# Rework of the last group's tail: earlier gating for the next-to-last tile, and the final tile's square, weighting, scaling and store shared among ScalarE, VectorE, GpSimd and SP

A Trainium2 kernel in raw Bass, reviewed for correctness before it was run.

## The reference

~~~python
import numpy as np
import jax
import jax.numpy as jnp
def _softmax(x, axis=-1):
    return jax.nn.softmax(x, axis=axis)
def _gelu(x):
    return jax.nn.gelu(x, approximate=True)
def _silu(x):
    return jax.nn.silu(x)
def _sigmoid(x):
    return jax.nn.sigmoid(x)
def _layernorm(x, axis=-1, eps=1e-05):
    m = jnp.mean(x, axis=axis, keepdims=True)
    v = jnp.var(x, axis=axis, keepdims=True)
    return (x - m) / jnp.sqrt(v + eps)
def _scatter_add(tgt, idx, src, axis=0):
    return tgt.at[idx].add(src)
def _segment_sum(src, seg, n):
    return jax.ops.segment_sum(src, seg, n)
kernel_name = 'mk_xattn_seq_d1_seqx_r4_bf79f8'
def setup_inputs(seed: int=0):
    np.random.seed(seed)
    _w = jnp.asarray
    def _rec_inputs():
        import jax
        import jax.numpy as jnp
        _rk = jax.random.key(seed)
        x = -0.000125 + 0.9999 * jax.random.normal(jax.random.fold_in(_rk, 1), (32, 112, 512), jnp.float32)
        _lenS = 112 - jax.random.randint(jax.random.fold_in(_rk, 7), (32,), 0, max(1, 112 // 4) + 1, jnp.int32)
        _lenS2 = 375 - jax.random.randint(jax.random.fold_in(_rk, 8), (32,), 0, max(1, 375 // 4) + 1, jnp.int32)
        _ctx_1024P = jax.random.normal(jax.random.fold_in(_rk, 11), (32, 16, 256), jnp.float32)
        _ctx_1024c = jax.random.dirichlet(jax.random.fold_in(_rk, 511), 0.3 * jnp.ones((16,), jnp.float32), (32, 375))
        _ctx_1024t = jnp.einsum('bsk,bkd->bsd', _ctx_1024c, _ctx_1024P)
        _ctx_1024t = _ctx_1024t * jax.lax.rsqrt(jnp.mean(jnp.square(_ctx_1024t)) + 1e-12) * 0.953939
        ctx_1024 = 4.13588e-05 + 0.999923 * (_ctx_1024t + 0.3 * jax.random.normal(jax.random.fold_in(_rk, 611), (32, 375, 256), jnp.float32))
        return (x, ctx_1024)
    x, ctx_1024 = _rec_inputs()
    def _L0_xattn_setup():
        import jax, jax.numpy as jnp
        import numpy as np
        EPS = 1e-06
        def _rmsnorm(x, w):
            var = jnp.mean(jnp.square(x), axis=-1, keepdims=True)
            return x * jax.lax.rsqrt(var + EPS) * w
        key = jax.random.key(seed)
        ks = jax.random.split(key, 6)
        B, N, M = (4, 1024, 512)
        d_model, memory_dim = (512, 256)
        hidden_states = jax.random.normal(ks[0], (B, N, d_model), dtype=jnp.float32)
        memory = jax.random.normal(ks[1], (B, M, memory_dim), dtype=jnp.float32)
        W_mem = jax.random.normal(ks[2], (d_model, memory_dim), dtype=jnp.float32) / np.sqrt(memory_dim)
        W_gate = jax.random.normal(ks[3], (d_model, 2 * d_model), dtype=jnp.float32) / np.sqrt(2 * d_model)
        b_gate = jax.random.normal(ks[4], (d_model,), dtype=jnp.float32) * 0.01
        norm_w = jnp.ones((d_model,), dtype=jnp.float32)
        return {'hidden_states': hidden_states, 'memory': memory, 'W_mem': W_mem, 'W_gate': W_gate, 'b_gate': b_gate, 'norm_w': norm_w}
    _L0_xattn_all = _L0_xattn_setup()
    _L0_xattn_in = {k: v for k, v in _L0_xattn_all.items() if k in ('W_mem', 'W_gate', 'b_gate', 'norm_w')}
    del _L0_xattn_all
    return {'x': x, 'ctx_1024': ctx_1024, 'L0_xattn_W_mem': _L0_xattn_in['W_mem'], 'L0_xattn_W_gate': _L0_xattn_in['W_gate'], 'L0_xattn_b_gate': _L0_xattn_in['b_gate'], 'L0_xattn_norm_w': _L0_xattn_in['norm_w']}
def reference(x, ctx_1024, L0_xattn_W_mem, L0_xattn_W_gate, L0_xattn_b_gate, L0_xattn_norm_w):
    import jax
    import jax.numpy as jnp
    def _L0_xattn_ref(hidden_states, memory, W_mem, W_gate, b_gate, norm_w):
        import jax, jax.numpy as jnp
        import numpy as np
        EPS = 1e-06
        def _rmsnorm(x, w):
            var = jnp.mean(jnp.square(x), axis=-1, keepdims=True)
            return x * jax.lax.rsqrt(var + EPS) * w
        D = hidden_states.shape[-1]
        memory_proj = jnp.einsum('bme,de->bmd', memory, W_mem)
        scores = jnp.einsum('bnd,bmd->bnm', hidden_states, memory_proj) / jnp.sqrt(jnp.float32(D))
        attn = jax.nn.softmax(scores, axis=-1)
        memory_context = jnp.einsum('bnm,bmd->bnd', attn, memory_proj)
        gate_input = jnp.concatenate([hidden_states, memory_context], axis=-1)
        gate = jax.nn.sigmoid(jnp.einsum('bnf,df->bnd', gate_input, W_gate) + b_gate)
        fused = hidden_states + gate * memory_context
        return _rmsnorm(fused, norm_w)
    x = _L0_xattn_ref(x, ctx_1024, L0_xattn_W_mem, L0_xattn_W_gate, L0_xattn_b_gate, L0_xattn_norm_w)
    return x
_drawn_inputs = setup_inputs
def setup_inputs(seed=0):
    import zlib
    import numpy as np
    out = dict(_drawn_inputs(seed))
    spreads = {'L0_xattn_norm_w': (1.0, 0.2)}
    factors = {'L0_xattn_b_gate': 50.561}
    for name, (base, spread) in spreads.items():
        noise = np.random.default_rng([zlib.crc32(name.encode()), seed]).standard_normal(out[name].shape)
        drawn = base * np.exp(spread * noise) if base else spread * noise
        out[name] = jnp.asarray(drawn.astype(out[name].dtype))
    for name, factor in factors.items():
        out[name] = (out[name] * factor).astype(out[name].dtype)
    return out
~~~

## The kernel before

This version passed the check below.

Parts that the change does not touch are left out, as marked.

~~~python
from contextlib import ExitStack
import concourse.bass as bass
from concourse import mybir
F32 = mybir.dt.float32
F32R = mybir.dt.float32r
ACT = mybir.ActivationFunctionType
ALU = mybir.AluOpType
AX = mybir.AxisListType
P = 128
BATCHES, ROWS, D = 32, 112, 512
KEYS, E = 375, 256
EPS = 1e-6
GROUP = 8
GROUPS = BATCHES // GROUP
COLS = GROUP * ROWS
TILES = COLS // P
DC, EC = D // P, E // P
KC = -(-KEYS // P)
KPAD = KC * P
KEVEN = KEYS + KEYS % 2
MEMT, MEM = EC * KEVEN, KC * E
UNITS = [(0, 256), (256, 320), (576, 320)]
PIECES = len(UNITS) * EC
WARM_UP = 8
SPLIT_AT = (4, 6, 7)
ALL = slice(0, D)
HALVES = [slice(0, D // 2), slice(D // 2, D)]
X_SLOTS = 4
# ... lines 29 to 34 left out
LAST_SLOT = (TILES - 1) % 2
def x_slot_use(g, t):
    slot = t % X_SLOTS
    a_group = len(range(slot, TILES, X_SLOTS))
    return a_group * g + t // X_SLOTS + 1
def y_slot_use(g, t):
    a_group = len(range(t % 2, TILES, 2))
    return a_group * g + t // 2
def build_gated_cross_attention(nc, x_d, xT_d, mems_d, first_d, wmT_d, wgT_d, b_d, nw_d, out_d):
    ctx = ExitStack()
    with ctx:
        def sb(name, shape, dt=F32):
            return ctx.enter_context(nc.sbuf_tensor(name, shape, dt))
        def pb(name, shape):
            return ctx.enter_context(nc.psum_tensor(name, shape, F32))
        def sem(name):
            return ctx.enter_context(nc.semaphore(name))
# ... lines 52 to 108 left out
        amT_ps = am_bank[:, E:E + EC * ROWS].rearrange("p (c n) -> p c n", c=EC)
        wmT_loaded, vectors_loaded = sem("wmT_loaded"), sem("vectors_loaded")
        first_loaded, wgx_loaded, wgc_loaded = sem("first_loaded"), sem("wgx_loaded"), sem("wgc_loaded")
        x0_hi_ready, x0_lo_ready = sem("x0_hi_ready"), sem("x0_lo_ready")
        x1_hi_ready, x1_lo_ready = sem("x1_hi_ready"), sem("x1_lo_ready")
        wgc_hi_ready, wgc_lo_ready = sem("wgc_hi_ready"), sem("wgc_lo_ready")
        zeros_ready = sem("zeros_ready")
        wm_hi_ready, wm_lo_ready = sem("wm_hi_ready"), sem("wm_lo_ready")
        wgx_hi_ready, wgx_lo_ready = sem("wgx_hi_ready"), sem("wgx_lo_ready")
        wmT_hi_ready, wmT_lo_ready = sem("wmT_hi_ready"), sem("wmT_lo_ready")
        wga_done, wga_hi_ready, wga_lo_ready = sem("wga_done"), sem("wga_hi_ready"), sem("wga_lo_ready")
        blank_ready, ident_ready, padding_ready = sem("blank_ready"), sem("ident_ready"), sem("padding_ready")
        constants_ready = sem("constants_ready")
        xT_loaded = [sem(f"xT_loaded{i}") for i in range(len(UNITS))]
        mems_loaded = [sem(f"mems_loaded{i}") for i in range(2)]
        x_loaded = [sem(f"x_loaded{i}") for i in range(X_SLOTS)]
        y_stored = [sem(f"y_stored{i}") for i in range(2)]
        xT_hi_ready, xT_lo_ready = sem("xT_hi_ready"), sem("xT_lo_ready")
        memT_hi_ready, memT_lo_ready = sem("memT_hi_ready"), sem("memT_lo_ready")
        mem_hi_ready, mem_lo_ready = sem("mem_hi_ready"), sem("mem_lo_ready")
        q_done, q_hi_ready, q_lo_ready = sem("q_done"), sem("q_hi_ready"), sem("q_lo_ready")
        scores_done, top_ready, shift_ready = sem("scores_done"), sem("top_ready"), sem("shift_ready")
        probs_ready, share_ready = sem("probs_ready"), sem("share_ready")
        pT_done, pT_hi_ready, pT_lo_ready = sem("pT_done"), sem("pT_hi_ready"), sem("pT_lo_ready")
        am_done, am_ready = sem("am_done"), sem("am_ready")
        amT_done, amT_hi_ready, amT_lo_ready = sem("amT_done"), sem("amT_hi_ready"), sem("amT_lo_ready")
        gate_x_done, gate_done, ctx_done = sem("gate_x_done"), sem("gate_done"), sem("ctx_done")
        z_ready, tanh_ready, u_ready, h_ready = sem("z_ready"), sem("tanh_ready"), sem("u_ready"), sem("h_ready")
        meansq_ready, guarded_ready, rstd_ready = sem("meansq_ready"), sem("guarded_ready"), sem("rstd_ready")
        y_ready = sem("y_ready")
        block = ctx.enter_context(nc.Block())
        @block.sync
        def _(sp):
            def load_xT(g, unit):
                c, n = UNITS[unit]
                sp.dma_start(xT_raw[:, DC * c:DC * (c + n)],
                             xT_d[g, :, DC * c:DC * (c + n)]).then_inc(xT_loaded[unit], 16)
            def load_memory(batch, slot):
                sp.dma_start(mems_raw[:, slot], mems_d[batch]).then_inc(mems_loaded[slot], 16)
            def load_memory_after(n, slot):
                sp.wait_ge(memT_lo_ready, n + 1)
                sp.wait_ge(mem_lo_ready, n + 1)
                load_memory(n + 2, slot)
            def load_x(tile, slot):
                sp.dma_start(x_rows[:, slot], x_d[tile]).then_inc(x_loaded[slot], 16)
            sp.dma_start(firsts[0], first_d[:, 0]).then_inc(first_loaded, 16)
            sp.dma_start(firsts[1], first_d[:, 1]).then_inc(xT_loaded[0], 16)
            load_xT(0, 1)
            sp.dma_start(wgc_raw, wgT_d[:, DC:2 * DC]).then_inc(wgc_loaded, 16)
            load_memory(0, 0)
            sp.dma_start(wgx_raw[:], wgT_d[:, 0:DC]).then_inc(wgx_loaded, 16)
            load_xT(0, 2)
            load_memory(1, 1)
            sp.wait_ge(wm_hi_ready, 2)
            sp.wait_ge(wm_lo_ready, 2)
            sp.wait_ge(x0_hi_ready, 1)
            sp.wait_ge(x0_lo_ready, 1)
            sp.wait_ge(xT_hi_ready, 1)
            sp.wait_ge(xT_lo_ready, 1)
            sp.dma_start(wmT_raw, wmT_d).then_inc(wmT_loaded, 16)
            load_memory_after(0, 0)
            sp.dma_start(b_gate[:], b_d.partition_broadcast(P)).then_inc(vectors_loaded, 16)
            sp.dma_start(norm_w[:], nw_d.partition_broadcast(P)).then_inc(vectors_loaded, 16)
            for slot in range(2):
                sp.sem_inc(y_stored[slot], 16)
            sp.wait_ge(wgx_lo_ready, DC)
            for t in range(X_SLOTS):
                load_x(t, t)
            def finish(g, t, last):
                sp.wait_ge(h_ready, TILES * g + t + 1)
                if t + X_SLOTS < TILES:
                    load_x(TILES * g + t + X_SLOTS, t % X_SLOTS)
                elif not last:
                    load_x(TILES * (g + 1) + t % X_SLOTS, t % X_SLOTS)
                sp.wait_ge(y_ready, TILES * g + t + 1)
                sp.dma_start(out_d[TILES * g + t], y[:, t % 2]).then_inc(y_stored[t % 2], 16)
            def group(g, last):
                for b in range(GROUP):
                    if not last or b + 3 < GROUP:
                        load_memory_after(GROUP * g + b + 1, (b + 1) % 2)
                    if not last and b in (1, 3, 5):
                        unit = b // 2
                        sp.wait_ge(xT_lo_ready, len(UNITS) * g + unit + 1)
                        load_xT(g + 1, unit)
                    if b >= 3:
                        finish(g, b - 3, last)
                finish(g, TILES - 2, last)
                if not last:
                    finish(g, TILES - 1, last)
            group(0, False)
            with sp.Fori(1, GROUPS - 1) as g:
                group(g, False)
            group(GROUPS - 1, True)
            for i, cols in enumerate(HALVES):
                sp.wait_ge(y_ready, TILES * GROUPS + i)
                sp.dma_start(out_d[TILES * GROUPS - 1][:, cols], y[:, LAST_SLOT, cols]).then_inc(y_stored[LAST_SLOT], 16)
            for slot in range(2):
                sp.wait_ge(y_stored[slot], 16 * (1 + y_slot_use(GROUPS, slot) + (slot == LAST_SLOT)))
        @block.tensor
        def _(pe):
            def high_lefts(out, lefts, rights, first=True):
                for i, ((l_hi, _), (r_hi, _)) in enumerate(zip(lefts, rights)):
                    pe.matmul(out, l_hi, r_hi, start=first and i == 0, stop=False)
                for (l_hi, _), (_, r_lo) in zip(lefts, rights):
                    pe.matmul(out, l_hi, r_lo, start=False, stop=False)
            def low_lefts(out, lefts, rights, last=True):
                for i, ((_, l_lo), (r_hi, _)) in enumerate(zip(lefts, rights)):
                    mm = pe.matmul(out, l_lo, r_hi, start=False, stop=last and i == len(lefts) - 1)
                return mm
            def product(out, lefts, rights, first=True, last=True):
                high_lefts(out, lefts, rights, first)
                return low_lefts(out, lefts, rights, last)
            WHOLE, OPEN, CLOSE = (0, 4), (0, 2), (2, 4)
            def chunks_of(part, n):
                return range(part[0] * n // 4, part[1] * n // 4)
            def q_piece(g, unit, half, part=WHOLE):
                n = EC * unit + half
                if half == 0 and part[0] == 0:
                    pe.wait_ge(xT_hi_ready, len(UNITS) * g + unit + 1)
                    pe.wait_ge(xT_lo_ready, len(UNITS) * g + unit + 1)
                if n >= 2 and part[0] == 0:
                    pe.wait_ge(q_lo_ready, PIECES * g + n - 1)
                c, w = UNITS[unit]
# ... lines 232 to 263 left out
            def am_turn(g, b):
# ... lines 265 to 267 left out
                mm.then_inc(amT_done, 1)
            def gate_x(g, t, part=WHOLE):
                pe.wait_ge(wgx_lo_ready, part[1] * DC // 4)
                if t == 1:
# ... lines 272 to 280 left out
            def am_columns(t, part=WHOLE):
                cols = slice(t * P, (t + 1) * P)
                return [(amT_hi[:, c, cols], amT_lo[:, c, cols]) for c in chunks_of(part, EC)]
            def gate_am(g, t):
                weights = [(wga_hi[:, c], wga_lo[:, c]) for c in range(EC)]
                pe.wait_ge(wga_lo_ready, EC)
# ... lines 287 to 289 left out
                low_lefts(gate_ps[t % 2][:], am_columns(t), weights).then_inc(gate_done, 1)
            def context(g, t, part=WHOLE, cols=ALL, bank=ctx_ps):
                pe.wait_ge(wmT_lo_ready, EC)
                if t > 0 and part[0] == 0:
                    pe.wait_ge(u_ready, TILES * g + t)
                mm = product(bank[:, cols], am_columns(t, part),
                             [(wmT_hi[:, c, cols], wmT_lo[:, c, cols]) for c in chunks_of(part, EC)],
                             part[0] == 0, part[1] == 4)
                if part[1] == 4:
                    mm.then_inc(ctx_done, 1)
            def fillers(g, b, last):
                if b == 0:
                    return ([(q_piece, 1, 1)], [(gate_x, 0, OPEN)], [(q_piece, 2, 0, OPEN)])
                if b == 1:
                    return ([(q_piece, 2, 0, CLOSE), (gate_x, 0, CLOSE)], [(gate_x, 1, OPEN)], [(q_piece, 2, 1, OPEN)])
                if b == GROUP - 1 and last:
                    return ([(gate_x, b - 1, (0, 3))], [(gate_am, b - 2)], [(context, b - 2, OPEN)])
                gates = [(q_piece, 2, 1, CLOSE), (gate_x, 1, CLOSE)] if b == 2 else [(gate_x, b - 1)]
                return (gates, [(gate_am, b - 2)], [(context, b - 2)])
            def group(g, last, first=False):
                for b in range(GROUP):
                    after_scores, after_probs, after_am = fillers(g, b, last)
                    if first and b == 0:
                        after_scores = []
                    if b > 0:
                        score(g, b)
                    for what, *which in after_scores:
                        what(g, *which)
                    probs_turn(g, b)
                    for what, *which in after_probs:
                        what(g, *which)
                    attend(g, b)
                    for what, *which in after_am:
                        what(g, *which)
                    am_turn(g, b)
                if last:
                    context(g, TILES - 2, CLOSE)
                    gate_x(g, TILES - 1, (3, 4))
                    gate_am(g, TILES - 1)
                    for cols, bank in zip(HALVES, late_ps):
                        context(g, TILES - 1, cols=cols, bank=bank)
                else:
                    q_piece(g + 1, 0, 0)
                    gate_am(g, TILES - 1)
                    context(g, TILES - 1)
                    q_piece(g + 1, 0, 1)
                    q_piece(g + 1, 1, 0)
                    score(g + 1, 0)
            def warm_up(products):
                for _ in range(products):
                    pe.matmul(score_ps[:], zeros[:, 0:P], zeros[:], start=True, stop=True)
            def q_kind(bank, unit, half, chunks, left, right):
                c, n = UNITS[unit]
                for i in chunks:
                    mm = pe.matmul(bank[:, 0:n], left[:, i, half * P:(half + 1) * P], right[:, i, c:c + n],
                                   start=left is wm_hi and right is xT_hi and i == 0,
                                   stop=right is xT_lo and i == DC - 1)
                if right is xT_lo and chunks[-1] == DC - 1:
                    mm.then_inc(q_done, 1)
            def first_q(chunks, left, right):
# ... lines 350 to 394 left out
            group(0, False, True)
            with pe.Fori(1, GROUPS - 1) as g:
                group(g, False)
            group(GROUPS - 1, True)
        @block.scalar
        def _(act):
            def high(out, in_):
                return act.activation(out, in_, ACT.Copy)
            def split_xT(g, unit):
                c, n = UNITS[unit]
                act.wait_ge(xT_loaded[unit], 16 * (g + 1))
                high(xT_hi[:, :, c:c + n], raw_of(unit)).then_inc(xT_hi_ready, 1)
            def split_memT(g, b):
                act.wait_ge(mems_loaded[b % 2], 16 * (GROUP // 2 * g + b // 2 + 1))
                high(memT_hi[:, b % 2], memT_raw[:, b % 2]).then_inc(memT_hi_ready, 1)
            def split_mem(g, b):
                act.wait_ge(mems_loaded[b % 2], 16 * (GROUP // 2 * g + b // 2 + 1))
                high(mem_hi[:, b % 2], mem_raw[:, b % 2]).then_inc(mem_hi_ready, 1)
            def q_high(g, unit, half, banks=q_ps):
                c, w = UNITS[unit]
                n = EC * unit + half
                act.wait_ge(q_done, PIECES * g + n + 1)
                high(qT_hi[:, half, c:c + w], banks[n % 2][:, 0:w]).then_inc(q_hi_ready, 1)
            def exponentials(g, b):
                act.wait_ge(shift_ready, GROUP * g + b + 1)
                act.activation(probs[:, b % 2, 0:KEYS], scores[:, 0:KEYS], ACT.Exp,
                               bias=shift[:, b % 2:b % 2 + 1], scale=D ** -0.5,
                               accum_out=total[:, b % 2:b % 2 + 1]).then_inc(probs_ready, 1)
            def square(g, t, cols=ALL, i=0):
                slot = t % 2 if cols == ALL else 2 + i
                act.wait_ge(h_ready, TILES * g + t + 1 + i)
                act.activation(squares[:, cols], h[:, t % 2, cols], ACT.Square, scale=D ** -0.5,
                               accum_out=meansq[:, slot:slot + 1]).then_inc(meansq_ready, 1)
            def tanh(g, t, cols=ALL, i=0):
                act.wait_ge(z_ready, TILES * g + t + 1 + i)
                act.activation(z[:, t % 2, cols], z[:, t % 2, cols], ACT.Tanh, scale=0.5).then_inc(tanh_ready, 1)
            half = DC // 2
            c, n = UNITS[0]
            act.wait_ge(first_loaded, 16)
            high(wm_hi[:, 0:half], wm_halves[0]).then_inc(wm_hi_ready, 1)
            high(xT_hi[:, 0:half, c:c + n], x0_halves[0]).then_inc(x0_hi_ready, 1)
            act.wait_ge(xT_loaded[0], 16)
            high(wm_hi[:, half:DC], wm_halves[1]).then_inc(wm_hi_ready, 1)
            high(xT_hi[:, half:DC, c:c + n], x0_halves[1]).then_inc(xT_hi_ready, 1)
            def wga_high(c):
                act.wait_ge(wga_done, c + 1)
                high(wga_hi[:, c], wga_ps[c][:]).then_inc(wga_hi_ready, 1)
            def wgx_high(i):
                act.wait_ge(wgx_loaded, 16)
                high(wgx_hi[:, i], wgx_raw[:, i]).then_inc(wgx_hi_ready, 1)
            def wgc_high(i):
                act.wait_ge(wgc_loaded, 16)
                high(wgc_hi[:, i], wgc_raw[:, i]).then_inc(wgc_hi_ready, 1)
            def wmT_high(c):
                act.wait_ge(wmT_loaded, 16)
                high(wmT_hi[:, c], wmT_raw[:, c]).then_inc(wmT_hi_ready, 1)
            c, n = UNITS[1]
            act.wait_ge(xT_loaded[1], 16)
            high(xT_hi[:, 0:half, c:c + n], raw_of(1, 0, half)).then_inc(x1_hi_ready, 1)
            high(xT_hi[:, half:DC, c:c + n], raw_of(1, half, DC)).then_inc(xT_hi_ready, 1)
# ... lines 455 to 466 left out
            split_xT(0, 2)
            act.wait_ge(padding_ready, 1)
            exponentials(0, 0)
            split_memT(0, 1)
            def group(g, last, first=False):
                for b in range(GROUP):
                    ahead = not last or b + 1 < GROUP
                    after = (g, b + 1) if b + 1 < GROUP else (g + 1, 0)
                    if first and b == 1:
                        wga_high(0)
                    elif b > 0 and ahead:
                        split_memT(*after)
                    if b > 0:
                        exponentials(g, b)
                    if first and b == 1:
                        wga_high(1)
                    elif b > 0 and ahead:
                        split_mem(*after)
                    if b >= 3:
                        square(g, b - 3)
                    if b in (1, 2) and not (first and b == 1):
                        q_high(g, 2, b - 1)
                    act.wait_ge(pT_done, GROUP * g + b + 1)
                    high(pT_hi[:, b % 2], probsT).then_inc(pT_hi_ready, 1)
                    if first and b == 1:
                        split_memT(*after)
                        q_high(g, 2, 0)
                        wmT_high(0)
                    if b == 0:
                        if not first:
                            split_memT(*after)
                            q_high(g, 1, 1)
                        else:
                            wgx_high(2)
                            wgx_high(3)
                        split_mem(*after)
                    if not last and b in SPLIT_AT:
                        unit = SPLIT_AT.index(b)
                        act.wait_ge(gate_x_done, TILES * g + last_tile_of(unit) + 1)
                        split_xT(g + 1, unit)
                    act.wait_ge(share_ready, GROUP * g + b + 1)
                    act.wait_ge(am_done, GROUP * g + b + 1)
                    act.activation(am[:], am_ps, ACT.Copy,
                                   scale=share[:, b % 2:b % 2 + 1]).then_inc(am_ready, 1)
                    if b >= 2:
                        tanh(g, b - 2)
                    act.wait_ge(amT_done, GROUP * g + b + 1)
                    high(amT_hi[:, :, b * ROWS:(b + 1) * ROWS], amT_ps).then_inc(amT_hi_ready, 1)
                    if first and b == 1:
                        wmT_high(1)
                        split_mem(*after)
                square(g, TILES - 2)
                if last:
                    for i, cols in enumerate(HALVES):
                        tanh(g, TILES - 1, cols, i)
                    for i, cols in enumerate(HALVES):
                        square(g, TILES - 1, cols, i)
                else:
                    q_high(g + 1, 0, 0)
                    tanh(g, TILES - 1)
                    q_high(g + 1, 0, 1)
                    square(g, TILES - 1)
                    q_high(g + 1, 1, 0)
                    exponentials(g + 1, 0)
            group(0, False, first=True)
            with act.Fori(1, GROUPS - 1) as g:
                group(g, False)
            group(GROUPS - 1, True)
        @block.vector
        def _(dve):
            def low(out, in_, high):
                return dve.tensor_tensor(out, in_, high.bitcast(F32), ALU.subtract)
            def q_low(g, unit, half, banks=q_ps):
                c, w = UNITS[unit]
# ... lines 541 to 544 left out
            def maximum(g, b):
# ... lines 546 to 548 left out
                dve.wait_ge(top_ready, GROUP * g + b + 1)
                dve.tensor_scalar(shift[:, s], top[:, s], -D ** -0.5, None, ALU.mult).then_inc(shift_ready, 1)
            def shares(g, b):
                s = slice(b % 2, b % 2 + 1)
                dve.wait_ge(probs_ready, GROUP * g + b + 1)
                dve.reciprocal(share[:, s], total[:, s]).then_inc(share_ready, 1)
            def pT_low(g, b):
                dve.wait_ge(pT_hi_ready, GROUP * g + b + 1)
                low(pT_lo[:, b % 2], probsT, pT_hi[:, b % 2]).then_inc(pT_lo_ready, 1)
            def amT_low(g, b):
                cols = slice(b * ROWS, (b + 1) * ROWS)
                dve.wait_ge(amT_hi_ready, GROUP * g + b + 1)
                low(amT_lo[:, :, cols], amT_ps, amT_hi[:, :, cols]).then_inc(amT_lo_ready, 1)
            def add_bias(g, t, cols=ALL):
                dve.wait_ge(vectors_loaded, 32)
                dve.wait_ge(gate_done, TILES * g + t + 1)
                dve.tensor_tensor(z[:, t % 2, cols], gate_ps[t % 2][:, cols], b_gate[:, cols], ALU.add).then_inc(z_ready, 1)
            def gate_context(g, t, cols=ALL, i=0, bank=ctx_ps):
                dve.wait_ge(tanh_ready, TILES * g + t + 1 + i)
                dve.wait_ge(ctx_done, TILES * g + t + 1 + i)
                dve.scalar_tensor_tensor(out=u[:, cols], in0=z[:, t % 2, cols], scalar=1.0, in1=bank[:, cols],
                                         op0=ALU.add, op1=ALU.mult).then_inc(u_ready, 1)
            def fuse(g, t, cols=ALL, i=0):
                dve.wait_ge(x_loaded[t % X_SLOTS], 16 * x_slot_use(g, t))
                dve.wait_ge(u_ready, TILES * g + t + 1 + i)
                dve.scalar_tensor_tensor(out=h[:, t % 2, cols], in0=u[:, cols], scalar=0.5,
                                         in1=x_rows[:, t % X_SLOTS, cols],
                                         op0=ALU.mult, op1=ALU.add).then_inc(h_ready, 1)
            def norm(g, t, cols=ALL):
                dve.wait_ge(rstd_ready, TILES * g + t + 1)
                dve.wait_ge(y_stored[t % 2], 16 * (y_slot_use(g, t) + 1))
                dve.scalar_tensor_tensor(out=y[:, t % 2, cols], in0=h[:, t % 2, cols],
                                         scalar=rstd[:, t % 2:t % 2 + 1], in1=norm_w[:, cols], op0=ALU.mult, op1=ALU.mult).then_inc(y_ready, 1)
            dve.memset(zeros[:], 0.0).then_inc(zeros_ready, 1)
            dve.memset(probs[:, :, KEYS:KPAD], 0.0).then_inc(padding_ready, 1)
            dve.memset(minus_half[:], -0.5).then_inc(constants_ready, 1)
            dve.memset(eps[:], EPS).then_inc(constants_ready, 1)
            half = DC // 2
            c, n = UNITS[0]
            dve.wait_ge(wm_hi_ready, 1)
            low(wm_lo[:, 0:half], wm_halves[0], wm_hi[:, 0:half]).then_inc(wm_lo_ready, 1)
            dve.wait_ge(x0_hi_ready, 1)
            low(xT_lo[:, 0:half, c:c + n], x0_halves[0], xT_hi[:, 0:half, c:c + n]).then_inc(x0_lo_ready, 1)
            dve.wait_ge(wm_hi_ready, 2)
            low(wm_lo[:, half:DC], wm_halves[1], wm_hi[:, half:DC]).then_inc(wm_lo_ready, 1)
            dve.wait_ge(xT_hi_ready, 1)
# ... lines 595 to 634 left out
            def group(g, last, first=False):
                for b in range(GROUP):
                    if b >= 3:
                        gate_context(g, b - 3)
                    if b >= 1:
                        amT_low(g, b - 1)
                    if b > 0:
                        maximum(g, b)
                    if first and b == 1:
                        wga_low(0)
                        mem_low(1)
                        wga_low(1)
                    if first and b == 2:
                        wmT_low(1)
                    if b >= 3:
                        fuse(g, b - 3)
                    shares(g, b)
                    pT_low(g, b)
                    if b == 0 and not first:
                        q_low(g, 1, 1)
                    if first and b == 0:
                        memT_low(1)
                        wgx_low(2)
                        wgx_low(3)
                    if b in (1, 2):
                        q_low(g, 2, b - 1)
                    if first and b == 1:
                        wmT_low(0)
                    if b >= 2:
                        add_bias(g, b - 2)
                    if b >= 3:
                        norm(g, b - 3)
                amT_low(g, GROUP - 1)
                gate_context(g, TILES - 2)
                fuse(g, TILES - 2)
                if last:
                    for cols in HALVES:
                        add_bias(g, TILES - 1, cols)
                    for i, cols in enumerate(HALVES):
                        gate_context(g, TILES - 1, cols, i, late_ps[i])
                    for i, cols in enumerate(HALVES):
                        fuse(g, TILES - 1, cols, i)
                    norm(g, TILES - 2)
                    for cols in HALVES:
                        norm(g, TILES - 1, cols)
                else:
                    q_low(g + 1, 0, 0)
                    add_bias(g, TILES - 1)
                    norm(g, TILES - 2)
                    gate_context(g, TILES - 1)
                    q_low(g + 1, 0, 1)
                    fuse(g, TILES - 1)
                    maximum(g + 1, 0)
                    q_low(g + 1, 1, 0)
                    norm(g, TILES - 1)
            group(0, False, first=True)
            with dve.Fori(1, GROUPS - 1) as g:
                group(g, False)
            group(GROUPS - 1, True)
        @block.gpsimd
        def _(pool):
            def low(out, in_, high):
                return pool.tensor_tensor(out, in_, high.bitcast(F32), ALU.subtract)
            def split_xT(g, unit):
                c, n = UNITS[unit]
                pool.wait_ge(xT_hi_ready, len(UNITS) * g + unit + 1)
                low(xT_lo[:, :, c:c + n], raw_of(unit), xT_hi[:, :, c:c + n]).then_inc(xT_lo_ready, 1)
            def split_memT(g, b):
                pool.wait_ge(memT_hi_ready, GROUP * g + b + 1)
                low(memT_lo[:, b % 2], memT_raw[:, b % 2], memT_hi[:, b % 2]).then_inc(memT_lo_ready, 1)
            def split_mem(g, b):
                pool.wait_ge(mem_hi_ready, GROUP * g + b + 1)
                low(mem_lo[:, b % 2], mem_raw[:, b % 2], mem_hi[:, b % 2]).then_inc(mem_lo_ready, 1)
            def inverse_rms(g, t):
                s = slice(t % 2, t % 2 + 1)
                pool.wait_ge(meansq_ready, TILES * g + t + 1)
                pool.tensor_tensor(guarded[:, s], meansq[:, s], eps[:], ALU.add).then_inc(guarded_ready, 1)
                pool.wait_ge(guarded_ready, TILES * g + t + 1)
                pool.tensor_tensor(rstd[:, s], guarded[:, s], minus_half[:], ALU.pow).then_inc(rstd_ready, 1)
            pool.memset(ident[:], 0.0).then_inc(blank_ready, 1)
            pool.wait_ge(blank_ready, 1)
            pool.affine_select(out=ident[:], in_=ident[:], compare_op=ALU.not_equal, fill=1.0, base=0,
                               pattern=[[-1, P]], channel_multiplier=1).then_inc(ident_ready, 1)
            pool.wait_ge(constants_ready, 2)
            def group(g, last, first=False):
                for b in range(GROUP):
                    ahead = (not last or b + 1 < GROUP) and not (first and b == 0)
                    if first and b == 1:
                        pool.wait_ge(memT_lo_ready, 2)
                        pool.wait_ge(mem_lo_ready, 2)
                    after = (g, b + 1) if b + 1 < GROUP else (g + 1, 0)
                    if ahead:
                        split_memT(*after)
                    if b >= 3:
                        inverse_rms(g, b - 3)
                    if ahead:
                        split_mem(*after)
                    if not last and b in SPLIT_AT:
                        split_xT(g + 1, SPLIT_AT.index(b))
                inverse_rms(g, TILES - 2)
                if not last:
                    inverse_rms(g, TILES - 1)
            group(0, False, first=True)
            with pool.Fori(1, GROUPS - 1) as g:
                group(g, False)
            group(GROUPS - 1, True)
            a, b = slice(2, 3), slice(3, 4)
            n = TILES * GROUPS
            pool.wait_ge(meansq_ready, n)
            pool.tensor_tensor(guarded[:, a], meansq[:, a], eps[:], ALU.add).then_inc(guarded_ready, 1)
            pool.wait_ge(guarded_ready, n)
            pool.wait_ge(meansq_ready, n + 1)
            pool.tensor_tensor(guarded[:, b], guarded[:, a], meansq[:, b], ALU.add).then_inc(guarded_ready, 1)
            pool.wait_ge(guarded_ready, n + 1)
            pool.tensor_tensor(rstd[:, LAST_SLOT:LAST_SLOT + 1], guarded[:, b], minus_half[:], ALU.pow).then_inc(rstd_ready, 1)
def kernel(x, ctx_1024, L0_xattn_W_mem, L0_xattn_W_gate, L0_xattn_b_gate, L0_xattn_norm_w):
    import numpy as np
    import concourse.bacc as bacc
    from concourse.bass_utils import run_bass_kernel_spmd
    x, memory, w_mem, w_gate, b_gate, norm_w = (
        np.asarray(a) for a in (x, ctx_1024, L0_xattn_W_mem, L0_xattn_W_gate, L0_xattn_b_gate, L0_xattn_norm_w))
    def chunked(a):
        *lead, rows, n = a.shape
        return np.ascontiguousarray(np.swapaxes(a.reshape(*lead, rows // P, P, n), -3, -2))
    def by_unit(a):
        blocks = [a[..., c:c + n].reshape(GROUPS, P, DC * n) for c, n in UNITS]
        return np.ascontiguousarray(np.concatenate(blocks, axis=-1))
    def padded(a, axis, size):
        width = [(0, 0)] * a.ndim
        width[axis] = (0, size - a.shape[axis])
        return np.pad(a, width)
    arrays = {
        "x": np.ascontiguousarray(x.reshape(GROUPS * TILES, P, D)),
        "xT": by_unit(chunked(np.swapaxes(x.reshape(GROUPS, COLS, D), 1, 2))),
        "mems": np.concatenate([chunked(padded(np.swapaxes(memory, 1, 2), 2, KEVEN)).reshape(BATCHES, P, MEMT),
                                chunked(padded(memory, 1, KPAD)).reshape(BATCHES, P, MEM)], axis=2),
        "first": np.concatenate([chunked(w_mem).reshape(P, 2, DC // 2 * E),
                                 by_unit(chunked(np.swapaxes(x.reshape(GROUPS, COLS, D), 1, 2)))[0, :, 0:DC * UNITS[0][1]].reshape(P, 2, -1)],
                                axis=2),
        "wmT": chunked(w_mem.T),
        "wgT": chunked(w_gate.T),
        "b": np.ascontiguousarray(b_gate),
        "nw": np.ascontiguousarray(norm_w),
    }
    nc = bacc.Bacc("TRN2", target_bir_lowering=False, num_devices=1)
    args = [nc.dram_tensor(f"in_{n}", a.shape, F32, kind="ExternalInput").ap() for n, a in arrays.items()]
    out = nc.dram_tensor("out", (GROUPS * TILES, P, D), F32, kind="ExternalOutput").ap()
# ... lines 782 to 785 left out
~~~

## The change

The change shortens the serial tail after the last batch. Tile 5's gate, context and tanh move ahead of the last attention turn, and VectorE takes over tile 5's square. For the final tile, ScalarE and VectorE each square one half while GpSimd and VectorE multiply the halves by `norm_w`, so that only a multiplication by `rstd` remains once the root is known. ScalarE then scales and stores one half, and VectorE scales the other half for SP to store.

~~~diff
--- before.py
+++ after.py
@@ -135,8 +135,9 @@
         gate_x_done, gate_done, ctx_done = sem("gate_x_done"), sem("gate_done"), sem("ctx_done")
         z_ready, tanh_ready, u_ready, h_ready = sem("z_ready"), sem("tanh_ready"), sem("u_ready"), sem("h_ready")
         meansq_ready, guarded_ready, rstd_ready = sem("meansq_ready"), sem("guarded_ready"), sem("rstd_ready")
         y_ready = sem("y_ready")
+        weighted_ready, late_y_ready = sem("weighted_ready"), sem("late_y_ready")
         block = ctx.enter_context(nc.Block())
         @block.sync
         def _(sp):
             def load_xT(g, unit):
@@ -198,11 +199,10 @@
             group(0, False)
             with sp.Fori(1, GROUPS - 1) as g:
                 group(g, False)
             group(GROUPS - 1, True)
-            for i, cols in enumerate(HALVES):
-                sp.wait_ge(y_ready, TILES * GROUPS + i)
-                sp.dma_start(out_d[TILES * GROUPS - 1][:, cols], y[:, LAST_SLOT, cols]).then_inc(y_stored[LAST_SLOT], 16)
+            sp.wait_ge(y_ready, TILES * GROUPS)
+            sp.dma_start(out_d[TILES * GROUPS - 1][:, HALVES[1]], y[:, LAST_SLOT, HALVES[1]]).then_inc(y_stored[LAST_SLOT], 16)
             for slot in range(2):
                 sp.wait_ge(y_stored[slot], 16 * (1 + y_slot_use(GROUPS, slot) + (slot == LAST_SLOT)))
         @block.tensor
         def _(pe):
@@ -302,9 +302,9 @@
                     return ([(q_piece, 1, 1)], [(gate_x, 0, OPEN)], [(q_piece, 2, 0, OPEN)])
                 if b == 1:
                     return ([(q_piece, 2, 0, CLOSE), (gate_x, 0, CLOSE)], [(gate_x, 1, OPEN)], [(q_piece, 2, 1, OPEN)])
                 if b == GROUP - 1 and last:
-                    return ([(gate_x, b - 1, (0, 3))], [(gate_am, b - 2)], [(context, b - 2, OPEN)])
+                    return ([(gate_x, b - 1, OPEN), (gate_am, b - 2)], [(context, b - 2)], [(gate_x, b - 1, (2, 3))])
                 gates = [(q_piece, 2, 1, CLOSE), (gate_x, 1, CLOSE)] if b == 2 else [(gate_x, b - 1)]
                 return (gates, [(gate_am, b - 2)], [(context, b - 2)])
             def group(g, last, first=False):
                 for b in range(GROUP):
@@ -322,9 +322,8 @@
                     for what, *which in after_am:
                         what(g, *which)
                     am_turn(g, b)
                 if last:
-                    context(g, TILES - 2, CLOSE)
                     gate_x(g, TILES - 1, (3, 4))
                     gate_am(g, TILES - 1)
                     for cols, bank in zip(HALVES, late_ps):
                         context(g, TILES - 1, cols=cols, bank=bank)
@@ -419,11 +418,11 @@
                 act.wait_ge(shift_ready, GROUP * g + b + 1)
                 act.activation(probs[:, b % 2, 0:KEYS], scores[:, 0:KEYS], ACT.Exp,
                                bias=shift[:, b % 2:b % 2 + 1], scale=D ** -0.5,
                                accum_out=total[:, b % 2:b % 2 + 1]).then_inc(probs_ready, 1)
-            def square(g, t, cols=ALL, i=0):
-                slot = t % 2 if cols == ALL else 2 + i
-                act.wait_ge(h_ready, TILES * g + t + 1 + i)
+            def square(g, t, cols=ALL):
+                slot = t % 2 if cols == ALL else 2
+                act.wait_ge(h_ready, TILES * g + t + 1)
                 act.activation(squares[:, cols], h[:, t % 2, cols], ACT.Square, scale=D ** -0.5,
                                accum_out=meansq[:, slot:slot + 1]).then_inc(meansq_ready, 1)
             def tanh(g, t, cols=ALL, i=0):
                 act.wait_ge(z_ready, TILES * g + t + 1 + i)
@@ -503,26 +502,35 @@
                     if not last and b in SPLIT_AT:
                         unit = SPLIT_AT.index(b)
                         act.wait_ge(gate_x_done, TILES * g + last_tile_of(unit) + 1)
                         split_xT(g + 1, unit)
+                    early = last and b == GROUP - 1
+                    if early:
+                        tanh(g, b - 2)
                     act.wait_ge(share_ready, GROUP * g + b + 1)
                     act.wait_ge(am_done, GROUP * g + b + 1)
                     act.activation(am[:], am_ps, ACT.Copy,
                                    scale=share[:, b % 2:b % 2 + 1]).then_inc(am_ready, 1)
-                    if b >= 2:
+                    if b >= 2 and not early:
                         tanh(g, b - 2)
                     act.wait_ge(amT_done, GROUP * g + b + 1)
                     high(amT_hi[:, :, b * ROWS:(b + 1) * ROWS], amT_ps).then_inc(amT_hi_ready, 1)
                     if first and b == 1:
                         wmT_high(1)
                         split_mem(*after)
-                square(g, TILES - 2)
                 if last:
                     for i, cols in enumerate(HALVES):
                         tanh(g, TILES - 1, cols, i)
-                    for i, cols in enumerate(HALVES):
-                        square(g, TILES - 1, cols, i)
+                    square(g, TILES - 1, HALVES[0])
+                    act.wait_ge(weighted_ready, 1)
+                    act.wait_ge(rstd_ready, TILES * GROUPS)
+                    act.activation(y[:, LAST_SLOT, HALVES[0]], y[:, LAST_SLOT, HALVES[0]], ACT.Copy,
+                                   scale=rstd[:, LAST_SLOT:LAST_SLOT + 1]).then_inc(late_y_ready, 1)
+                    act.wait_ge(late_y_ready, 1)
+                    act.dma_start(out_d[TILES * GROUPS - 1][:, HALVES[0]],
+                                  y[:, LAST_SLOT, HALVES[0]]).then_inc(y_stored[LAST_SLOT], 16)
                 else:
+                    square(g, TILES - 2)
                     q_high(g + 1, 0, 0)
                     tanh(g, TILES - 1)
                     q_high(g + 1, 0, 1)
                     square(g, TILES - 1)
@@ -562,14 +570,14 @@
             def add_bias(g, t, cols=ALL):
                 dve.wait_ge(vectors_loaded, 32)
                 dve.wait_ge(gate_done, TILES * g + t + 1)
                 dve.tensor_tensor(z[:, t % 2, cols], gate_ps[t % 2][:, cols], b_gate[:, cols], ALU.add).then_inc(z_ready, 1)
-            def gate_context(g, t, cols=ALL, i=0, bank=ctx_ps):
+            def gate_context(g, t, cols=ALL, i=0, bank=ctx_ps, u=u):
                 dve.wait_ge(tanh_ready, TILES * g + t + 1 + i)
                 dve.wait_ge(ctx_done, TILES * g + t + 1 + i)
                 dve.scalar_tensor_tensor(out=u[:, cols], in0=z[:, t % 2, cols], scalar=1.0, in1=bank[:, cols],
                                          op0=ALU.add, op1=ALU.mult).then_inc(u_ready, 1)
-            def fuse(g, t, cols=ALL, i=0):
+            def fuse(g, t, cols=ALL, i=0, u=u):
                 dve.wait_ge(x_loaded[t % X_SLOTS], 16 * x_slot_use(g, t))
                 dve.wait_ge(u_ready, TILES * g + t + 1 + i)
                 dve.scalar_tensor_tensor(out=h[:, t % 2, cols], in0=u[:, cols], scalar=0.5,
                                          in1=x_rows[:, t % X_SLOTS, cols],
@@ -578,8 +586,23 @@
                 dve.wait_ge(rstd_ready, TILES * g + t + 1)
                 dve.wait_ge(y_stored[t % 2], 16 * (y_slot_use(g, t) + 1))
                 dve.scalar_tensor_tensor(out=y[:, t % 2, cols], in0=h[:, t % 2, cols],
                                          scalar=rstd[:, t % 2:t % 2 + 1], in1=norm_w[:, cols], op0=ALU.mult, op1=ALU.mult).then_inc(y_ready, 1)
+            def square_here(n, cols, slot):
+                t = n % TILES
+                dve.wait_ge(h_ready, n + 1 + (cols == HALVES[1]))
+                dve.scalar_tensor_tensor(out=squares[:, cols], in0=h[:, t % 2, cols], scalar=1.0 / D, in1=h[:, t % 2, cols],
+                                         op0=ALU.mult, op1=ALU.mult,
+                                         accum_out=meansq[:, slot:slot + 1]).then_inc(meansq_ready, 1)
+            def weight_last():
+                dve.wait_ge(y_stored[LAST_SLOT], 16 * (y_slot_use(GROUPS - 1, TILES - 1) + 1))
+                dve.scalar_tensor_tensor(out=y[:, LAST_SLOT, HALVES[1]], in0=h[:, LAST_SLOT, HALVES[1]], scalar=1.0,
+                                         in1=norm_w[:, HALVES[1]], op0=ALU.mult, op1=ALU.mult).then_inc(weighted_ready, 1)
+            def scale_last():
+                dve.wait_ge(weighted_ready, 2)
+                dve.wait_ge(rstd_ready, TILES * GROUPS)
+                dve.tensor_scalar(y[:, LAST_SLOT, HALVES[1]], y[:, LAST_SLOT, HALVES[1]],
+                                  rstd[:, LAST_SLOT:LAST_SLOT + 1], None, ALU.mult).then_inc(y_ready, 1)
             dve.memset(zeros[:], 0.0).then_inc(zeros_ready, 1)
             dve.memset(probs[:, :, KEYS:KPAD], 0.0).then_inc(padding_ready, 1)
             dve.memset(minus_half[:], -0.5).then_inc(constants_ready, 1)
             dve.memset(eps[:], EPS).then_inc(constants_ready, 1)
@@ -647,8 +670,11 @@
                     if first and b == 2:
                         wmT_low(1)
                     if b >= 3:
                         fuse(g, b - 3)
+                    early = last and b == GROUP - 1
+                    if early:
+                        add_bias(g, b - 2)
                     shares(g, b)
                     pT_low(g, b)
                     if b == 0 and not first:
                         q_low(g, 1, 1)
@@ -659,26 +685,34 @@
                     if b in (1, 2):
                         q_low(g, 2, b - 1)
                     if first and b == 1:
                         wmT_low(0)
-                    if b >= 2:
+                    if b >= 2 and not early:
                         add_bias(g, b - 2)
                     if b >= 3:
                         norm(g, b - 3)
-                amT_low(g, GROUP - 1)
-                gate_context(g, TILES - 2)
-                fuse(g, TILES - 2)
                 if last:
+                    n = TILES * GROUPS
+                    gate_context(g, TILES - 2)
+                    fuse(g, TILES - 2)
+                    square_here(n - 2, ALL, (TILES - 2) % 2)
+                    amT_low(g, GROUP - 1)
+                    norm(g, TILES - 2)
                     for cols in HALVES:
                         add_bias(g, TILES - 1, cols)
                     for i, cols in enumerate(HALVES):
-                        gate_context(g, TILES - 1, cols, i, late_ps[i])
-                    for i, cols in enumerate(HALVES):
-                        fuse(g, TILES - 1, cols, i)
-                    norm(g, TILES - 2)
-                    for cols in HALVES:
-                        norm(g, TILES - 1, cols)
+                        gate_context(g, TILES - 1, cols, i, late_ps[i], late_ps[i])
+                        fuse(g, TILES - 1, cols, i, late_ps[i])
+                    square_here(n - 1, HALVES[1], 3)
+                    dve.wait_ge(meansq_ready, n + 1)
+                    dve.wait_ge(guarded_ready, n)
+                    dve.tensor_scalar(guarded[:, 3:4], meansq[:, 3:4], guarded[:, 2:3], None, ALU.add).then_inc(guarded_ready, 1)
+                    weight_last()
+                    scale_last()
                 else:
+                    amT_low(g, GROUP - 1)
+                    gate_context(g, TILES - 2)
+                    fuse(g, TILES - 2)
                     q_low(g + 1, 0, 0)
                     add_bias(g, TILES - 1)
                     norm(g, TILES - 2)
                     gate_context(g, TILES - 1)
@@ -741,11 +775,11 @@
             a, b = slice(2, 3), slice(3, 4)
             n = TILES * GROUPS
             pool.wait_ge(meansq_ready, n)
             pool.tensor_tensor(guarded[:, a], meansq[:, a], eps[:], ALU.add).then_inc(guarded_ready, 1)
-            pool.wait_ge(guarded_ready, n)
-            pool.wait_ge(meansq_ready, n + 1)
-            pool.tensor_tensor(guarded[:, b], guarded[:, a], meansq[:, b], ALU.add).then_inc(guarded_ready, 1)
+            pool.wait_ge(y_stored[LAST_SLOT], 16 * (y_slot_use(GROUPS - 1, TILES - 1) + 1))
+            pool.tensor_tensor(y[:, LAST_SLOT, HALVES[0]], h[:, LAST_SLOT, HALVES[0]], norm_w[:, HALVES[0]],
+                               ALU.mult).then_inc(weighted_ready, 1)
             pool.wait_ge(guarded_ready, n + 1)
             pool.tensor_tensor(rstd[:, LAST_SLOT:LAST_SLOT + 1], guarded[:, b], minus_half[:], ALU.pow).then_inc(rstd_ready, 1)
 def kernel(x, ctx_1024, L0_xattn_W_mem, L0_xattn_W_gate, L0_xattn_b_gate, L0_xattn_norm_w):
     import numpy as np
~~~

## The check

The check is the build for the chip, then a run in the instruction-level simulator with its race detector on. The run must end, and the outputs must be finite and agree with the reference within bounds. The ways it can end:

A. it passes
B. a data race: two accesses to the same memory (SBUF, PSUM or DRAM) that nothing orders, a PSUM bank conflict among them
C. a semaphore race: a wait that different increments can meet, or an increment or clear that is not ordered with a wait and can change what the wait sees
D. deadlock or hang: instructions wait on each other for ever, whether the build finds the cycle, the simulator stops, or the run times out
E. NaN or inf turns up in an output or on the way
F. wrong values: finite, but they differ from the reference by more than the check allows
G. a read of memory that was never written or still holds another tile's data, or an access out of bounds
H. the build refuses the kernel: no space, an operand or instruction that the hardware rules do not allow, or a check of the builder such as low-precision accumulation
I. the chip stops the program with an error

## The review, before the run

Numbers used: `TILES` = 7, `GROUPS` = 4, n = 28, `LAST_SLOT` = 0, last group g = 3.

**Deadlock.** At b = 7 PE runs `score`, `gate_x(6, OPEN)`, `gate_am(5)`, then `probs_turn`. `gate_am(5)` needs `amT` up to batch 6, which VectorE finishes at the start of its b = 7. The early `add_bias(5)` waits for `gate_done` 27, which PE gives before `probs_turn`. The early `tanh(5)` waits for that bias. `context(5)` waits for `u_ready` 26, from `gate_context(4)`. `norm(5)` waits for `rstd_ready` 27, which needs `meansq_ready` 27 from `square_here(n - 2, ...)`, earlier on VectorE. No cycle.

**Stores.** `y_stored[0]` gets 1 + 15 + 2 increments of 16, which is 288. SP waits for 16·(1+16+1) = 288. Both weighting writers of the last `y` slot wait for 256 first. `y_ready` reaches 28 only in `scale_last`. Safe.

**Buffers.** `fuse(5)` and `fuse(6)` overwrite `h` slots whose `norm` ran earlier on VectorE. That `norm` had waited for `rstd`, hence for the square. `square_here` for tile 5 follows ScalarE's `square(4)` through `tanh_ready` 27. ScalarE's half square follows tile 5's through `h_ready` 28. The two halves of `squares` are disjoint.

**PSUM.** `late_ps[i]` now also holds `u`, written in place by VectorE as fp32. Each instruction has one PSUM tensor input, which the Trainium skill's PSUM page allows. `context(6)` runs after `gate_am(6)`, which needs `amT_lo` for batch 7, so moving `amT_low(7)` later frees no bank too soon.

**guarded_ready.** VectorE waits for 28 before it adds, and GpSimd waits for 29. The two engines' increments are ordered.

**Numerics.** The scale `1.0 / D` with `h` times `h` gives the mean. `eps` is added once. Weighting before scaling is equivalent. `accum_out` on `scalar_tensor_tensor` is new here and is a small build risk.

**meansq_ready (least trusted).** It used to be incremented by ScalarE alone, so the values 28 and 29 had fixed meanings. Now ScalarE's `square(g, TILES - 1, HALVES[0])` writes column 2, and VectorE's `square_here(n - 1, HALVES[1], 3)` writes column 3. Each adds one to a count of 27.

ScalarE starts after `h_ready` 28. VectorE goes on through the second half's `gate_context` and `fuse`, which wait for `tanh_ready` 29 and `ctx_done` 29. Both ScalarE tanh halves precede its square, so nothing on VectorE waits for ScalarE's square.

GpSimd still does `pool.wait_ge(meansq_ready, n)` and then reads `meansq[:, a]`, column 2. VectorE's increment alone can take the count to 28, and then column 2 may not be written yet. ScalarE will usually win, since it has one instruction against three on VectorE, but no edge says so. VectorE's own wait for n + 1 is sound because it needs both.

**weighted_ready.** The same shape appears again. GpSimd adds one for `HALVES[0]` and VectorE adds one in `weight_last()` for `HALVES[1]`. Once GpSimd's `guarded` add is done, the two run concurrently. ScalarE's `act.wait_ge(weighted_ready, 1)` wants GpSimd's increment, but VectorE's can meet it. The following wait on `rstd_ready` 28 covers the data, because GpSimd issues the power after the weighting. The wait on the count remains ambiguous. `scale_last` waits for 2 and is sound.

Elsewhere the kernel orders shared counters deliberately, for example `pool.wait_ge(memT_lo_ready, 2)` before GpSimd takes over VectorE's count. These two places have no such edge. Values would probably be right in simulated timing, so the race detector is the likely first complaint, and about the semaphore rather than the bytes.

Chances: A 16, B 8, C 67, D 2, E 1, F 1, G 1, H 4, I 0.

Forecast: C

## The result

The version failed with a semaphore race.

~~~text
SemaphoreRace: DVE (I-3437) increments semaphore 165:meansq_ready from 28 to 29 and is not ordered after Pool (I-3690)'s wait for it >= 28, which can be met by Activation (I-2735) (incremented it to 28) and also by this update: on hardware the wait may pass after either.
~~~

## The repair

A later version passed the same check. Against the failing version:

~~~diff
--- before.py
+++ after.py
@@ -130,19 +130,20 @@
         scores_done, top_ready, shift_ready = sem("scores_done"), sem("top_ready"), sem("shift_ready")
         probs_ready, share_ready = sem("probs_ready"), sem("share_ready")
         pT_done, pT_hi_ready, pT_lo_ready = sem("pT_done"), sem("pT_hi_ready"), sem("pT_lo_ready")
         am_done, am_ready = sem("am_done"), sem("am_ready")
         amT_done, amT_hi_ready, amT_lo_ready = sem("amT_done"), sem("amT_hi_ready"), sem("amT_lo_ready")
         gate_x_done, gate_done, ctx_done = sem("gate_x_done"), sem("gate_done"), sem("ctx_done")
         z_ready, tanh_ready, u_ready, h_ready = sem("z_ready"), sem("tanh_ready"), sem("u_ready"), sem("h_ready")
         meansq_ready, guarded_ready, rstd_ready = sem("meansq_ready"), sem("guarded_ready"), sem("rstd_ready")
         y_ready = sem("y_ready")
-        weighted_ready, late_y_ready = sem("weighted_ready"), sem("late_y_ready")
+        weighted_ready = [sem(f"weighted_ready{i}") for i in range(2)]
+        last_square_ready, late_y_ready = sem("last_square_ready"), sem("late_y_ready")
         block = ctx.enter_context(nc.Block())
         @block.sync
         def _(sp):
             def load_xT(g, unit):
                 c, n = UNITS[unit]
                 sp.dma_start(xT_raw[:, DC * c:DC * (c + n)],
                              xT_d[g, :, DC * c:DC * (c + n)]).then_inc(xT_loaded[unit], 16)
             def load_memory(batch, slot):
                 sp.dma_start(mems_raw[:, slot], mems_d[batch]).then_inc(mems_loaded[slot], 16)
@@ -515,19 +516,19 @@
                     act.wait_ge(amT_done, GROUP * g + b + 1)
                     high(amT_hi[:, :, b * ROWS:(b + 1) * ROWS], amT_ps).then_inc(amT_hi_ready, 1)
                     if first and b == 1:
                         wmT_high(1)
                         split_mem(*after)
                 if last:
                     for i, cols in enumerate(HALVES):
                         tanh(g, TILES - 1, cols, i)
                     square(g, TILES - 1, HALVES[0])
-                    act.wait_ge(weighted_ready, 1)
+                    act.wait_ge(weighted_ready[0], 1)
                     act.wait_ge(rstd_ready, TILES * GROUPS)
                     act.activation(y[:, LAST_SLOT, HALVES[0]], y[:, LAST_SLOT, HALVES[0]], ACT.Copy,
                                    scale=rstd[:, LAST_SLOT:LAST_SLOT + 1]).then_inc(late_y_ready, 1)
                     act.wait_ge(late_y_ready, 1)
                     act.dma_start(out_d[TILES * GROUPS - 1][:, HALVES[0]],
                                   y[:, LAST_SLOT, HALVES[0]]).then_inc(y_stored[LAST_SLOT], 16)
                 else:
                     square(g, TILES - 2)
                     q_high(g + 1, 0, 0)
@@ -581,30 +582,30 @@
                 dve.wait_ge(u_ready, TILES * g + t + 1 + i)
                 dve.scalar_tensor_tensor(out=h[:, t % 2, cols], in0=u[:, cols], scalar=0.5,
                                          in1=x_rows[:, t % X_SLOTS, cols],
                                          op0=ALU.mult, op1=ALU.add).then_inc(h_ready, 1)
             def norm(g, t, cols=ALL):
                 dve.wait_ge(rstd_ready, TILES * g + t + 1)
                 dve.wait_ge(y_stored[t % 2], 16 * (y_slot_use(g, t) + 1))
                 dve.scalar_tensor_tensor(out=y[:, t % 2, cols], in0=h[:, t % 2, cols],
                                          scalar=rstd[:, t % 2:t % 2 + 1], in1=norm_w[:, cols], op0=ALU.mult, op1=ALU.mult).then_inc(y_ready, 1)
-            def square_here(n, cols, slot):
+            def square_here(n, cols, slot, done):
                 t = n % TILES
                 dve.wait_ge(h_ready, n + 1 + (cols == HALVES[1]))
                 dve.scalar_tensor_tensor(out=squares[:, cols], in0=h[:, t % 2, cols], scalar=1.0 / D, in1=h[:, t % 2, cols],
                                          op0=ALU.mult, op1=ALU.mult,
-                                         accum_out=meansq[:, slot:slot + 1]).then_inc(meansq_ready, 1)
+                                         accum_out=meansq[:, slot:slot + 1]).then_inc(done, 1)
             def weight_last():
                 dve.wait_ge(y_stored[LAST_SLOT], 16 * (y_slot_use(GROUPS - 1, TILES - 1) + 1))
                 dve.scalar_tensor_tensor(out=y[:, LAST_SLOT, HALVES[1]], in0=h[:, LAST_SLOT, HALVES[1]], scalar=1.0,
-                                         in1=norm_w[:, HALVES[1]], op0=ALU.mult, op1=ALU.mult).then_inc(weighted_ready, 1)
+                                         in1=norm_w[:, HALVES[1]], op0=ALU.mult, op1=ALU.mult).then_inc(weighted_ready[1], 1)
             def scale_last():
-                dve.wait_ge(weighted_ready, 2)
+                dve.wait_ge(weighted_ready[1], 1)
                 dve.wait_ge(rstd_ready, TILES * GROUPS)
                 dve.tensor_scalar(y[:, LAST_SLOT, HALVES[1]], y[:, LAST_SLOT, HALVES[1]],
                                   rstd[:, LAST_SLOT:LAST_SLOT + 1], None, ALU.mult).then_inc(y_ready, 1)
             dve.memset(zeros[:], 0.0).then_inc(zeros_ready, 1)
             dve.memset(probs[:, :, KEYS:KPAD], 0.0).then_inc(padding_ready, 1)
             dve.memset(minus_half[:], -0.5).then_inc(constants_ready, 1)
             dve.memset(eps[:], EPS).then_inc(constants_ready, 1)
             half = DC // 2
             c, n = UNITS[0]
@@ -688,28 +689,28 @@
                         wmT_low(0)
                     if b >= 2 and not early:
                         add_bias(g, b - 2)
                     if b >= 3:
                         norm(g, b - 3)
                 if last:
                     n = TILES * GROUPS
                     gate_context(g, TILES - 2)
                     fuse(g, TILES - 2)
-                    square_here(n - 2, ALL, (TILES - 2) % 2)
+                    square_here(n - 2, ALL, (TILES - 2) % 2, meansq_ready)
                     amT_low(g, GROUP - 1)
                     norm(g, TILES - 2)
                     for cols in HALVES:
                         add_bias(g, TILES - 1, cols)
                     for i, cols in enumerate(HALVES):
                         gate_context(g, TILES - 1, cols, i, late_ps[i], late_ps[i])
                         fuse(g, TILES - 1, cols, i, late_ps[i])
-                    square_here(n - 1, HALVES[1], 3)
-                    dve.wait_ge(meansq_ready, n + 1)
+                    square_here(n - 1, HALVES[1], 3, last_square_ready)
+                    dve.wait_ge(last_square_ready, 1)
                     dve.wait_ge(guarded_ready, n)
                     dve.tensor_scalar(guarded[:, 3:4], meansq[:, 3:4], guarded[:, 2:3], None, ALU.add).then_inc(guarded_ready, 1)
                     weight_last()
                     scale_last()
                 else:
                     amT_low(g, GROUP - 1)
                     gate_context(g, TILES - 2)
                     fuse(g, TILES - 2)
                     q_low(g + 1, 0, 0)
@@ -772,19 +773,19 @@
             with pool.Fori(1, GROUPS - 1) as g:
                 group(g, False)
             group(GROUPS - 1, True)
             a, b = slice(2, 3), slice(3, 4)
             n = TILES * GROUPS
             pool.wait_ge(meansq_ready, n)
             pool.tensor_tensor(guarded[:, a], meansq[:, a], eps[:], ALU.add).then_inc(guarded_ready, 1)
             pool.wait_ge(y_stored[LAST_SLOT], 16 * (y_slot_use(GROUPS - 1, TILES - 1) + 1))
             pool.tensor_tensor(y[:, LAST_SLOT, HALVES[0]], h[:, LAST_SLOT, HALVES[0]], norm_w[:, HALVES[0]],
-                               ALU.mult).then_inc(weighted_ready, 1)
+                               ALU.mult).then_inc(weighted_ready[0], 1)
             pool.wait_ge(guarded_ready, n + 1)
             pool.tensor_tensor(rstd[:, LAST_SLOT:LAST_SLOT + 1], guarded[:, b], minus_half[:], ALU.pow).then_inc(rstd_ready, 1)
 def kernel(x, ctx_1024, L0_xattn_W_mem, L0_xattn_W_gate, L0_xattn_b_gate, L0_xattn_norm_w):
     import numpy as np
     import concourse.bacc as bacc
     from concourse.bass_utils import run_bass_kernel_spmd
     x, memory, w_mem, w_gate, b_gate, norm_w = (
         np.asarray(a) for a in (x, ctx_1024, L0_xattn_W_mem, L0_xattn_W_gate, L0_xattn_b_gate, L0_xattn_norm_w))
     def chunked(a):
~~~

## Why

**The fault.** For the final tile of the last group two engines add to `meansq_ready` without any order between them, and GpSimd waits for a value that either of them can produce.

After tile 5 of the last group the count is TILES * GROUPS - 1 = 27. Two increments remain, both for the final tile:

- ScalarE: `square(g, TILES - 1, HALVES[0])`, which writes column 2 of `meansq`.
- VectorE: `square_here(n - 1, HALVES[1], 3)`, which writes column 3.

GpSimd then runs `pool.wait_ge(meansq_ready, n)` with n = 28 and reads `meansq[:, a]`, which is column 2. It therefore needs ScalarE's increment in particular, but the count carries no name.

ScalarE's square starts after `h_ready` 28, from VectorE's first `fuse`. VectorE goes on through the second half's `gate_context`, `fuse` and `square_here`. Those wait for both tanh halves, which precede ScalarE's square, so nothing makes VectorE wait for that square before its own increment.

The first edge from GpSimd back to VectorE after that wait is `dve.wait_ge(guarded_ready, n)`. It stands after `square_here` in the code, so it is too late to hold the increment back.

In the simulated run ScalarE came first and made 28, and VectorE then made 29. The message states this: VectorE's step "from 28 to 29" is "not ordered after" GpSimd's wait, which "can be met by Activation" and "also by this update".

The version before did both final squares on ScalarE, one after the other, so 28 always meant column 2.

**The repair.** The lines that cure it give VectorE's last square its own semaphore: the `done` parameter of `square_here`, the call with `last_square_ready`, and `dve.wait_ge(last_square_ready, 1)`. Only ScalarE can now take `meansq_ready` to 28.

The replaced wait loses nothing. VectorE still waits for its own column 3. ScalarE's column 2 reaches it through `guarded_ready` 28, which GpSimd raises only after reading that column. This adds real ordering and does not merely quiet the checker.

Tile 5's `square_here` keeps `meansq_ready`, and that handover is ordered both ways. Before it, VectorE's `norm` of tile 4 has waited for `rstd_ready` 26, so GpSimd is past its wait for 26. After it, `norm(g, TILES - 2)` waits for `rstd_ready` 27 before the `fuse` that lets ScalarE add the 28th.

**The other lines.** Splitting `weighted_ready` into two has no part in the printed message. The failing version had the same shape there: `act.wait_ge(weighted_ready, 1)` wanted GpSimd's increment, and `weight_last()` could supply it. With two semaphores each wait has one source, and of the weighting `scale_last` rightly waits for its own half alone.

The message names one race only. Whether the detector would have objected to `weighted_ready` next is not run, nor is a version that repairs `meansq_ready` alone. The final values of the failing version are not shown either.

## On a chip

It could do harm: the Trainium skill's "Trainium Architecture — The Big Picture" says that engines run in parallel and are ordered only by semaphores. By the code, if VectorE's square finished first, GpSimd could read column 2 too early, and a wrong `rstd` would then scale the whole final tile. ScalarE has the shorter path, so this may be rare; no chip run is shown.

## The review in hindsight

The review was right and named the semaphore, the wait and both increments before the run. The deciding step was "It used to be incremented by ScalarE alone, so the values 28 and 29 had fixed meanings." It then looked for an edge that would hold VectorE back: "nothing on VectorE waits for ScalarE's square". Its guess that "ScalarE will usually win" agrees with the order in the message. It also pointed at `weighted_ready`, which the repair splits.

One check was incomplete. Tile 5's handover on `meansq_ready` was treated for deadlock and as an order of writes: "`square_here` for tile 5 follows ScalarE's `square(4)` through `tanh_ready` 27." Whether GpSimd's waits for 26 and 27 were each passed before the next engine's increment was not worked out. They are, through the `norm` calls' waits on `rstd_ready`, but that was the same question that decided the failure.

## What to carry to other kernels

When work moves from one engine to another, list every semaphore whose increments now come from two engines, and for each wait ask which increments could reach its value. A wait for the total of all the increments is met only when all have arrived; a wait for a smaller value is sound if every increment beyond those it stands for is ordered after those increments, as when one engine made both final squares one after the other, or after that wait, as `norm` does for tile 5 here. If no such edge exists, give each producer its own semaphore. The right order in one simulated run does not prove that an edge exists: here the expected engine did come first, and the check still failed.
